# A change to a kernel

A Trainium2 kernel in Tile for eight cores. Each change is traced through the code before it is run; then its result is given, and at the end why.

## The inputs

From the reference program:

~~~python
kernel_name = 'mk_prb_d1_jaxref_r4_a3a1dd'
~~~

The reference program's inputs, by name, type and shape, before any split over the cores:

~~~text
L0_attn_x: bfloat16 [2, 2048, 256]
L0_attn_Wqk_t: bfloat16 [256, 256]
L0_attn_Wv_t: bfloat16 [256, 256]
L0_attn_Wo_t: bfloat16 [256, 256]
L0_attn_tau_t: bfloat16 [16, 1, 1]
L0_attn_Wqk_c: bfloat16 [256, 256]
L0_attn_Wv_c: bfloat16 [256, 256]
L0_attn_Wo_c: bfloat16 [256, 256]
L0_attn_tau_c: bfloat16 [8, 1, 1]
L0_attn_ln1_w: bfloat16 [256]
L0_attn_ln1_b: bfloat16 [256]
L0_attn_ln2_w: bfloat16 [256]
L0_attn_ln2_b: bfloat16 [256]
L0_attn_gamma1: bfloat16 [256]
L0_attn_gamma2: bfloat16 [256]
L0_ffn_router_W: bfloat16 [256, 8]
L0_ffn_router_b: bfloat16 [8]
L0_ffn_W1: bfloat16 [8, 256, 1024]
L0_ffn_b1: bfloat16 [8, 1024]
L0_ffn_W2: bfloat16 [8, 1024, 256]
L0_ffn_b2: bfloat16 [8, 256]
~~~

## The kernel

This version passes the check below.

~~~python
import concourse.bass as bass
import concourse.tile as tile
from concourse import mybir
from concourse.libnrt import logical_to_physical_core_id
from concourse.masks import make_identity
from concourse.kernels.custom_comms.operand import get_peer_info
dt = mybir.dt
BF, F32 = dt.bfloat16, dt.float32
A = mybir.AluOpType
AF = mybir.ActivationFunctionType
AX = mybir.AxisListType
EPS = 1e-5
ALL = [list(range(8))]
def input_shard_spec():
    head4 = ("core_b", "hbm")
    return {
        "L0_attn_x": ("core_a", None, None),
        "L0_attn_Wqk_t": (None, head4),
        "L0_attn_Wv_t": (None, head4),
        "L0_attn_tau_t": (head4, None, None),
    }
def kernel(tc, ins, outs):
    nc = tc.nc
    V, S, G, PE, SY = nc.vector, nc.scalar, nc.gpsimd, nc.tensor, nc.sync
    out = outs[0]
    x = ins["L0_attn_x"]
    from contextlib import ExitStack
    es = ExitStack()
    with es:
        cst = es.enter_context(tc.sbuf_pool(name="cst", bufs=1))
        wk = es.enter_context(tc.sbuf_pool(name="wk", bufs=2))
        ep = es.enter_context(tc.sbuf_pool(name="ep", bufs=7))
        wpl = es.enter_context(tc.sbuf_pool(name="wpl", bufs=6))
        dr = es.enter_context(tc.tile_pool(name="dram", bufs=1, space=bass.MemoryType.DRAM))
        sp_ = es.enter_context(tc.psum_pool(name="sps", bufs=3))
        op_ = es.enter_context(tc.psum_pool(name="ops", bufs=1))
        mp_ = es.enter_context(tc.psum_pool(name="mps", bufs=1))
        def chip(arm):
            rank = arm.logical % 8
            return rank, [type(arm.pa).from_phys(logical_to_physical_core_id(arm.logical - rank + r, arm.node_id_4),
                                                 node_id=arm.node_id_4) for r in range(8)]
        def ct(shape, dtype, name):
            return cst.tile(shape, dtype, name=name)
        wide = [True]
        def misc():
            if wide[0]:
                return sp_.tile([128, 1024], F32, name="sm", tag="s")[:, 0:512]
            return mp_.tile([128, 512], F32, name="misc", tag="misc")[:]
        def miscb():
            if wide[0]:
                return sp_.tile([128, 2048], BF, name="smb", tag="s")[:, 0:1024]
            return mp_.tile([128, 1024], BF, name="miscb", tag="misc")[:]
        es.enter_context(tc.manual_schedule(engines={mybir.EngineType.PE, mybir.EngineType.Activation}))
        S.preload_act_table_set("natural_log_exp_and_others")
        idf = ct([128, 128], F32, "idf")
        with tc.high_priority(offset=600):
            make_identity(nc, idf[:])
        idb = ct([128, 128], BF, "idb")
        with tc.high_priority(offset=600):
            G.tensor_copy(idb[:], idf[:])
        epst = ct([128, 1], F32, "epst")
        eps2 = ct([128, 1], F32, "eps2")
        with tc.high_priority(offset=600):
            G.memset(epst[:], EPS)
            G.memset(eps2[:], EPS * EPS + EPS)
        warm = ct([128, 512], BF, "warm")
        V.memset(warm[:], 0.0)
        snd = [ct([128, 1024], BF, f"snd{i}") for i in range(2)]
        snT = [ct([128, 16, 32], BF, f"snT{i}") for i in range(2)]
        pbat = PE.partition_id() // 4
        vp = V.partition_id() // 4
        vbat, vb4 = vp * 4, vp * 512
        xt = [ct([128, 4, 256], BF, f"xt{P}") for P in range(4)]
        xv = x.rearrange("b (P p q) d -> (b P) p q d", P=4, q=4)
        for q in (0, 2):
            SY.dma_start(out=xt[0][:, q:q + 2], in_=xv[0][:, q:q + 2])
        for P in range(1, 4):
            SY.dma_start(out=xt[P][:], in_=xv[P])
        tau4 = ct([128, 4], BF, "tau4")
        S.dma_start(out=tau4[:], in_=ins["L0_attn_tau_t"].rearrange("h a b -> (a b) h").broadcast_to([128, 4]))
        vec = [ct([4, 128], BF, f"vec{i}") for i in range(2)]
        for i, n in enumerate(("ln1_w", "ln1_b")):
            S.dma_start(out=vec[0][2 * i:2 * i + 2], in_=ins["L0_attn_" + n].rearrange("(k p) -> k p", p=128))
        wq = ct([128, 2, 64], BF, "wq")
        S.dma_start(out=wq[:], in_=ins["L0_attn_Wqk_t"].rearrange("(k p) c -> p k c", p=128))
        wv = ct([128, 2, 64], BF, "wv")
        S.dma_start(out=wv[:], in_=ins["L0_attn_Wv_t"].rearrange("(k p) c -> p k c", p=128))
        pid = SY.partition_id()
        xo = ct([128, 4, 256], BF, "xo")
        SY.dma_start(out=xo[:], in_=x.rearrange("b (P p q) d -> (b q) p P d", P=4, q=4)[bass.ds(pid % 4, 1)][0])
        for i, n in enumerate(("ln2_w", "ln2_b")):
            SY.dma_start(out=vec[1][2 * i:2 * i + 2], in_=ins["L0_attn_" + n].rearrange("(k p) -> k p", p=128))
        rw = ct([128, 2, 8], BF, "rw")
        SY.dma_start(out=rw[:], in_=ins["L0_ffn_router_W"].rearrange("(k p) c -> p k c", p=128))
        rb = ct([128, 8], BF, "rb")
        SY.dma_start(out=rb[:], in_=ins["L0_ffn_router_b"].rearrange("(o c) -> o c", o=1).broadcast_to([128, 8]))
        b1r = ct([64, 128], BF, "b1r")
        SY.dma_start(out=b1r[:], in_=ins["L0_ffn_b1"].rearrange("e (f p) -> (e f) p", p=128))
        b2 = ct([8, 256], BF, "b2")
        SY.dma_start(out=b2[:], in_=ins["L0_ffn_b2"][:, :])
        wqc = ct([128, 2, 256], BF, "wqc")
        SY.dma_start(out=wqc[:], in_=ins["L0_attn_Wqk_c"].rearrange("(k p) c -> p k c", p=128))
        wvc = ct([128, 2, 256], BF, "wvc")
        SY.dma_start(out=wvc[:], in_=ins["L0_attn_Wv_c"].rearrange("(k p) c -> p k c", p=128))
        woc = ct([128, 2, 256], BF, "woc")
        SY.dma_start(out=woc[:], in_=ins["L0_attn_Wo_c"].rearrange("(k p) c -> p k c", p=128))
        gam1 = ct([128, 256], BF, "gam1")
        SY.dma_start(out=gam1[:], in_=ins["L0_attn_gamma1"].rearrange("(o c) -> o c", o=1).broadcast_to([128, 256]))
        gam2 = ct([128, 256], BF, "gam2")
        SY.dma_start(out=gam2[:], in_=ins["L0_attn_gamma2"].rearrange("(o c) -> o c", o=1).broadcast_to([128, 256]))
        tauc = ct([128, 2], BF, "tauc")
        tcv = ins["L0_attn_tau_c"].rearrange("(v k) a b -> k (a b) v", k=4)
        for k in range(4):
            SY.dma_start(out=tauc[32 * k:32 * k + 32], in_=tcv[k].broadcast_to([32, 2]), allow_slow_non_contiguous=True)
        wo = ct([128, 4, 256], BF, "wo")
        G.memset(wo[:], 0.0)
        wov = ins["L0_attn_Wo_t"].rearrange("(R h d) c -> h d R c", h=4, d=16)
        for h in range(4):
            SY.dma_start(out=wo[32 * h:32 * h + 16], in_=wov[h])
        def busy(n):
            if not wt:
                wt.append(mp_.tile([128, 512], F32, name="misc", tag="misc"))
            for _ in range(n):
                PE.matmul(wt[0][:], lhsT=warm[:, 0:128], rhs=warm[:], start=True, stop=True)
        wt = []
        wps = misc()
        for _ in range(14):
            PE.matmul(wps, lhsT=warm[:, 0:128], rhs=warm[:], start=True, stop=True)
        def rsq(out_ap, in_ap, bias, scale=1.0):
            t = wk.tile([128, 4], F32, name="rsqt")
            n = in_ap.shape[1]
            S.activation(t[:, 0:n], in_ap, AF.Ln, bias=bias, scale=scale)
            S.activation(out_ap, t[:, 0:n], AF.Exp, scale=-0.5)
        behind = []
        def seq(op):
            with ExitStack() as order:
                if behind:
                    order.enter_context(tc.issue_after(behind[-1]))
                behind.append(op().ins)
        def moments(mv, xx, st=None, qs=range(4)):
            st = st or wk.tile([128, 4, 6], F32, name="st")
            for q in qs:
                V.bn_stats(st[:, q, :], xx[:, q, :])
            V.bn_aggr(mv[:, qs[0], :], st[:, qs[0], :])
            for q in qs[1:]:
                V.bn_aggr(mv[:, q, :], st[:, q, :])
        lnv = ct([128, 8], F32, "lnv")
        def vectors(i):
            pv = miscb()
            PE.transpose(pv[:, 0:4], vec[i][:], idb[0:4, 0:4])
            (V.tensor_copy if i else S.copy)(lnv[:, 4 * i:4 * i + 4], pv[:, 0:4])
        def lnc(i, k):
            return lnv[:, 2 * i + k:2 * i + k + 1]
        lb1 = ct([128, 2, 128], BF, "lb1")
        lb2 = ct([128, 2, 128], BF, "lb2")
        vb = ct([128, 64], F32, "vb")
        def vbias():
            pb = misc()
            for k in range(2):
                PE.matmul(pb[:, 0:64], lhsT=lb1[:, k, :], rhs=wv[:, k, :], start=(k == 0), stop=(k == 1))
            V.tensor_copy(vb[:], pb[:, 0:64])
        LT, RT, VA, LR = [], [], [], []
        for P in range(4):
            if P == 0:
                LR.append(None)
                LT.append(ct([128, 512], BF, "LT0"))
                RT.append(ct([128, 512], BF, "RT0"))
            else:
                LR.append(ct([128, 1024], BF, f"LR{P}"))
                LT.append(LR[P][:, 0:512])
                RT.append(LR[P][:, 512:1024])
            VA.append(ct([128, 4, 4, 32], BF, f"VA{P}"))
            with tc.high_priority(offset=500 if P < 1 else 0):
                G.memset(VA[P][:, :, :, 16:32], 1.0)
        Lx = [ct([128, 4, 4, 32], BF, f"Lx{i}") for i in range(2)]
        Rx = [ct([128, 4, 4, 32], BF, f"Rx{i}") for i in range(2)]
        for i in range(2):
            with tc.high_priority(offset=500):
                G.memset(Lx[i][:, :, :, 16:32], 0.0)
                G.memset(Rx[i][:, :, :, 16:32], 0.0)
                G.memset(Lx[i][:, :, :, 18:20], 1.0)
                G.memset(Rx[i][:, :, :, 16:18], 1.0)
        wp = ct([128, 2, 128], BF, "wp")
        def build_wp():
            stau = ct([128, 4], F32, "stau")
            G.tensor_scalar(stau[:], tau4[:], 1e-18, 0.5, op0=A.max, op1=A.mult)
            S.activation(stau[:], stau[:], AF.Ln)
            S.activation(stau[:], stau[:], AF.Exp, scale=0.5)
            vectors(0)
            for k in range(2):
                seq(lambda: V.scalar_tensor_tensor(
                    wp[:, k, 0:64].rearrange("p (h d) -> p h d", d=16),
                    wq[:, k, :].rearrange("p (h d) -> p h d", d=16), lnc(0, k),
                    stau[:].unsqueeze(2).broadcast_to([128, 4, 16]), op0=A.mult, op1=A.mult))
                G.tensor_scalar(wp[:, k, 64:128], wv[:, k, :], lnc(0, k), None, op0=A.mult)
            for k in range(2):
                S.copy(lb1[:, k, :], lnc(1, k).broadcast_to([128, 128]))
        mark = {}
        mvg = ct([128, 2, 4, 2], F32, "mvg")
        scg = ct([128, 2, 4], F32, "scg")
        def group():
            with tc.issue_after(mark[4]):
                for i, xx in enumerate((xt[3], xo)):
                    moments(mvg[:, i], xx)
            yield -2
            lv = wk.tile([128, 2, 4], F32, name="lv")
            S.activation(lv[:, 0, :], mvg[:, 0, :, 1], AF.Ln, bias=eps2[:], scale=1.0 + EPS)
            S.activation(lv[:, 1, :], mvg[:, 1, :, 1], AF.Ln, bias=epst[:])
            S.activation(scg[:], lv[:], AF.Exp, scale=-0.5)
        def prep(P):
            if P < 3:
                mv = wk.tile([128, 4, 2], F32, name="mv")
                if P == 2:
                    with tc.issue_after(mark[3]):
                        moments(mv, xt[P])
                else:
                    st = wk.tile([128, 4, 6], F32, name="st")
                    for q in range(4):
                        seq(lambda: V.bn_stats(st[:, q, :], xt[P][:, q, :]))
                        if P == 1 and q in (0, 1):
                            yield -1
                        if q:
                            seq(lambda: V.bn_aggr(mv[:, q - 1, :], st[:, q - 1, :]))
                    if P == 0:
                        next(p1)
                    seq(lambda: V.bn_aggr(mv[:, 3, :], st[:, 3, :]))
                yield -1
                sc = wk.tile([128, 4], F32, name="sc")
                rsq(sc[:], mv[:, :, 1], eps2[:], 1.0 + EPS)
            else:
                mv, sc = mvg[:, 0], scg[:, 0, :]
            z = wk.tile([128, 4, 256], BF, name="z")
            if P > 0:
                nm = wk.tile([128, 4], F32, name="nm")
                G.tensor_tensor(nm[:], mv[:, :, 0], sc[:], op=A.mult)
                G.tensor_scalar(nm[:], nm[:], -1.0, None, op0=A.mult)
            for q in range(4):
                if P in (1, 3) or (P == 2 and q > 1):
                    zi = G.tensor_scalar(z[:, q, :], xt[P][:, q, :], sc[:, q:q + 1], nm[:, q:q + 1], op0=A.mult, op1=A.add)
                elif P == 0:
                    seq(lambda: V.tensor_scalar(z[:, q, :], xt[P][:, q, :], mv[:, q, 0:1], sc[:, q:q + 1], op0=A.subtract, op1=A.mult))
                else:
                    zi = V.tensor_scalar(z[:, q, :], xt[P][:, q, :], mv[:, q, 0:1], sc[:, q:q + 1], op0=A.subtract, op1=A.mult)
                if P == 2 and q == 3:
                    mark[2] = zi.ins
            if P == 2:
                with tc.issue_after(mark[2]):
                    for i in range(2):
                        G.memset(snd[i][:], 0.0)
                        G.memset(snT[i][:], 0.0)
            yield -1
            if P == 0:
                zT = [wk.tile([128, 512], BF, name=f"zT{k}", bufs=1) for k in range(2)]
                pz = [miscb()[:, 0:512] for k in range(2)]
            else:
                zt = wk.tile([128, 2, 512], BF, name="zT")
                zT = [zt[:, k, :] for k in range(2)]
                pzz = miscb()
                pz = [pzz[:, 0:512], pzz[:, 512:1024]]
            for k in range(2):
                for q in range(4):
                    PE.transpose(pz[k][:, q * 128:q * 128 + 128], z[:, q, k * 128:k * 128 + 128], idb[:])
            with ExitStack() as order:
                if P == 1:
                    order.enter_context(tc.issue_after(mark[3]))
                if P == 0:
                    seq(lambda: V.tensor_copy(zT[0][:], pz[0]))
                    S.copy(zT[1][:], pz[1])
                else:
                    V.tensor_copy(zt[:].rearrange("p k t -> p (k t)"), pzz)
            yield 1
            pr = misc()
            for q in range(4):
                for k in range(2):
                    PE.matmul(pr[:, q * 128:q * 128 + 128], lhsT=zT[k][:, q * 128:q * 128 + 128], rhs=wp[:, k, :],
                              start=(k == 0), stop=(k == 1))
            prv = pr.rearrange("p (q c h d) -> p q c h d", q=4, c=2, h=4)
            L, R = Lx[P % 2], Rx[P % 2]
            do = seq if P == 0 else lambda op: op()
            do(lambda: V.tensor_copy(L[:, :, :, 0:16], prv[:, :, 0]))
            sq = wk.tile([128, 16, 16], F32, name="sq")
            Lv = L[:].rearrange("p q h d -> p (q h) d")
            Rv = R[:].rearrange("p q h d -> p (q h) d")
            if P < 1:
                S.copy(R[:, :, :, 0:16], prv[:, :, 0])
            else:
                V.tensor_copy(Rv[:, :, 0:16], Lv[:, :, 0:16])
            q2 = wk.tile([128, 16], F32, name="q2")
            do(lambda: V.tensor_tensor(sq[:], Lv[:, :, 0:16], Lv[:, :, 0:16], op=A.mult))
            do(lambda: V.tensor_reduce(q2[:], sq[:], axis=AX.X, op=A.add))
            do(lambda: V.tensor_scalar(Lv[:, :, 16], q2[:], -0.5, None, op0=A.mult))
            do(lambda: V.scalar_tensor_tensor(Lv[:, :, 17], q2[:], -0.5, Lv[:, :, 16], op0=A.mult, op1=A.subtract))
            ri = []
            do(lambda: ri.append(V.tensor_copy(Rv[:, :, 18:20], Lv[:, :, 16:18])) or ri[0])
            do(lambda: V.tensor_tensor(VA[P][:, :, :, 0:16], prv[:, :, 1],
                                       vb[:].rearrange("p (h d) -> p h d", h=4).unsqueeze(1).broadcast_to([128, 4, 4, 16]), op=A.add))
            if P == 1:
                mark[4] = ri[0].ins
            yield 2
            pl = miscb()
            pr_ = miscb() if P == 0 else pl[:, 512:1024]
            for q in range(4):
                PE.transpose(pl[:, q * 128:q * 128 + 128], L[:, q].rearrange("p h d -> p (h d)"), idb[:])
            for q in range(4):
                PE.transpose(pr_[:, q * 128:q * 128 + 128], R[:, q].rearrange("p h d -> p (h d)"), idb[:])
            if P < 1:
                S.copy(LT[P][:], pl[:, 0:512])
                seq(lambda: V.tensor_copy(RT[P][:], pr_[:, 0:512]))
                mark[3] = behind[-1]
            else:
                V.tensor_copy(LR[P][:], pl)
        qcb = ct([128, 256], F32, "qcb")
        vcb = ct([128, 2], F32, "vcb")
        wqc2 = ct([128, 2, 256], BF, "wqc2")
        wvc2 = ct([128, 2, 256], BF, "wvc2")
        ones = ct([128, 128], F32, "ones")
        i32 = ct([128, 32], F32, "i32")
        tcs = ct([128, 2], F32, "tcs")
        def tailw():
            vectors(1)
            yield 1
            for k in range(2):
                G.tensor_copy(lb2[:, k, :], lnc(3, k).broadcast_to([128, 128]))
            with tc.issue_after(mark[5]):
                for R4 in range(4):
                    G.tensor_mul(wo[:, R4, :], wo[:, R4, :], gam1[:])
            pb2 = misc()
            for k in range(2):
                PE.matmul(pb2[:, 0:256], lhsT=lb2[:, k, :], rhs=wqc[:, k, :], start=(k == 0), stop=(k == 1))
            V.tensor_copy(qcb[:], pb2[:, 0:256])
            yield 1
            pb3 = misc()
            for m in range(2):
                for k in range(2):
                    PE.matmul(pb3[:, m:m + 1], lhsT=wvc[:, k, m * 128:m * 128 + 128], rhs=lb2[:, k, 0:1],
                              start=(k == 0), stop=(k == 1))
            V.tensor_copy(vcb[:], pb3[:, 0:2])
            with tc.issue_after(mark[5]):
                for k in range(2):
                    G.tensor_scalar(wqc2[:, k, :], wqc[:, k, :], lnc(2, k), None, op0=A.mult)
                    G.tensor_scalar(wvc2[:, k, :], wvc[:, k, :], lnc(2, k), None, op0=A.mult)
                    G.tensor_mul(woc[:, k, :], woc[:, k, :], gam2[:])
            yield 1
            with tc.issue_after(mark[5]):
                G.tensor_scalar(tcs[:], tauc[:], 2048.0 ** -0.5, None, op0=A.mult)
                G.tensor_copy(i32[0:32, :], idf[0:32, 0:32])
                for k in range(1, 4):
                    G.tensor_copy(i32[32 * k:32 * k + 32, :], idf[32 * k:32 * k + 32, 32 * k:32 * k + 32])
                G.memset(ones[:], 0.0)
                for k in range(4):
                    G.memset(ones[32 * k:32 * k + 32, 32 * k:32 * k + 32], 1.0)
        NB, NO, SL = 16, 7, 64
        W1, W2 = ins["L0_ffn_W1"], ins["L0_ffn_W2"]
        xn = ct([128, 4, 256], F32, "xn")
        xnb = ct([128, 4, 256], BF, "xnb")
        xnT = ct([128, 2, 512], F32, "xnT")
        base = ct([128, 4, 256], F32, "base")
        gate = ct([128, 4], F32, "gate")
        posi = ct([128, 4], dt.int32, "posi")
        b1T = ct([128, NB, 8], F32, "b1T")
        exi = ct([128, NO], dt.int32, "exi")
        XD = dr.tile([NB * SL, 256], BF, name="XD")
        YD = dr.tile([NB * SL, 256], BF, name="YD")
        zer = ct([128, 256], BF, "zer")
        G.memset(zer[:], 0.0)
        XDv = XD[:].rearrange("(n p) d -> p n d", p=128)
        YDv = YD[:].rearrange("(n p) d -> n p d", p=128)
        zero_dma = SY.dma_start(out=XDv, in_=zer[:].unsqueeze(1).broadcast_to([128, NB // 2, 256])).ins
        xg = ct([128, NB // 2, 256], BF, "xg")
        xgT = ct([128, NB // 2, 2, 128], BF, "xgT")
        i8 = ct([128, 8], F32, "i8")
        rk = ct([128, 8], F32, "rk")
        triu = ct([128, 128], BF, "triu")
        oneb = ct([128, 128], BF, "oneb")
        rwf = ct([128, 2, 8], F32, "rwf")
        G.iota(i8[:], pattern=[[1, 8]], base=0, channel_multiplier=0, allow_small_or_imprecise_dtypes=True)
        G.iota(rk[:], pattern=[[-1, 8]], base=8, channel_multiplier=0, allow_small_or_imprecise_dtypes=True)
        G.memset(oneb[:], 1.0)
        G.affine_select(out=triu[:], in_=oneb[:], pattern=[[1, 128]], compare_op=A.is_gt, fill=0.0, base=0, channel_multiplier=-1)
        wtiles = {}
        worder = [(0, n) for n in range(2)]
        for n in range(0, 8 + NO + 2, 2):
            worder += [(1, m) for m in (n - 2, n - 1) if 0 <= m < 8 + NO]
            worder += [(0, m) for m in (n + 2, n + 3) if m < 8 + NO]
        wdone = min(i for i, (_, n) in enumerate(worder) if n >= 8)
        expert = {}
        def wload(which, n):
            w = wpl.tile([128, 2048], BF, name="w%d" % (which + 1), tag="w%d" % (which + 1))
            src = (W1.rearrange("e (k p) f -> e p k f", p=128), W2.rearrange("e (f p) c -> e p f c", p=128))[which]
            if n >= 8 and n not in expert:
                expert[n] = SY.value_load(exi[0:1, n - 8:n - 7], min_val=0, max_val=7)
            w = w[:].rearrange("p (k f) -> p k f", k=src.shape[2])
            SY.dma_start(out=w, in_=src[n] if n < 8 else src[bass.ds(expert[n], 1)][0])
            wtiles[which, n] = w
        def b3(ap):
            return ap.unsqueeze(2).broadcast_to([128, 4, 8])
        def b4(ap):
            return ap.unsqueeze(1).broadcast_to([128, 4, 8])
        gd = ct([128, 4, 8], F32, "gd")
        sel = ct([128, NO, 8], F32, "sel")
        def router():
            with tc.issue_after(mark[4]):
                V.tensor_copy(rwf[:], rw[:])
            nm = wk.tile([128, 4], F32, name="nm")
            G.tensor_tensor(nm[:], mvg[:, 1, :, 0], scg[:, 1, :], op=A.mult)
            G.tensor_scalar(nm[:], nm[:], -1.0, None, op0=A.mult)
            for q in range(4):
                G.tensor_scalar(xn[:, q, :], xo[:, q, :], scg[:, 1, q:q + 1], nm[:, q:q + 1], op0=A.mult, op1=A.add)
            mark[5] = G.tensor_copy(xnb[:], xn[:]).ins
            yield -1
            for k in range(2):
                pt = misc()
                for q in range(4):
                    PE.transpose(pt[:, q * 128:q * 128 + 128], xn[:, q, k * 128:k * 128 + 128], idf[:])
                V.tensor_copy(xnT[:, k, :], pt)
                yield 1
            lg = ct([128, 4, 8], F32, "lg")
            for q0_ in (0, 2):
                plg = misc()
                for q in (q0_, q0_ + 1):
                    for k in range(2):
                        PE.matmul(plg[:, q * 8:q * 8 + 8], lhsT=xnT[:, k, q * 128:q * 128 + 128], rhs=rwf[:, k, :],
                                  start=(k == 0), stop=(k == 1))
                V.tensor_tensor(lg[:, q0_:q0_ + 2, :], plg[:, q0_ * 8:q0_ * 8 + 16].rearrange("p (q e) -> p q e", e=8),
                                rb[:].unsqueeze(1).broadcast_to([128, 2, 8]), op=A.add)
                if q0_ == 0:
                    yield 1
            mx = ct([128, 4], F32, "mx")
            V.tensor_reduce(mx[:], lg[:], axis=AX.X, op=A.max)
            V.tensor_tensor(lg[:], lg[:], b3(mx[:]), op=A.subtract)
            sc8 = ct([128, 4, 8], F32, "sc8")
            V.scalar_tensor_tensor(sc8[:], lg[:], 0.0, b4(rk[:]), op0=A.is_ge, op1=A.mult)
            V.tensor_reduce(mx[:], sc8[:], axis=AX.X, op=A.max)
            oh = ct([128, 4, 8], F32, "oh")
            V.tensor_tensor(oh[:], sc8[:], b3(mx[:]), op=A.is_equal)
            ohb = ct([128, 4, 8], BF, "ohb")
            V.tensor_copy(ohb[:], oh[:])
            yield 1
            eg = ct([128, 4, 8], F32, "eg")
            S.activation(eg[:], lg[:], AF.Exp)
            gs = ct([128, 4], F32, "gs")
            V.tensor_reduce(gs[:], eg[:], axis=AX.X, op=A.add)
            V.reciprocal(gate[:], gs[:])
            V.tensor_tensor(gd[:], oh[:], b3(gate[:]), op=A.mult)
            pc = misc()
            for q in range(4):
                for q1_ in range(q + 1):
                    PE.matmul(pc[:, q * 8:q * 8 + 8], lhsT=(triu if q1_ == q else oneb)[:], rhs=ohb[:, q1_, :],
                              start=(q1_ == 0), stop=(q1_ == q))
            for q in range(4):
                PE.matmul(pc[:, 32:40], lhsT=oneb[:], rhs=ohb[:, q, :], start=(q == 0), stop=(q == 3))
            cm = ct([128, 5, 8], F32, "cm")
            V.tensor_copy(cm[:].rearrange("p a e -> p (a e)"), pc[:, 0:40])
            cnt = cm[:, 4, :]
            cum = [ct([128, 16], F32, f"cum{i}") for i in range(4)]
            for i in range(4):
                G.memset(cum[i][:, 0:8], 0.0)
            ext = cum[0][:, 8:16]
            V.tensor_scalar(ext, cnt, float(SL), None, op0=A.is_gt)
            for i in range(2, 8):
                V.scalar_tensor_tensor(ext, cnt, float(SL * i), ext, op0=A.is_gt, op1=A.add)
            for i, sh in enumerate((1, 2, 4)):
                V.tensor_tensor(cum[i + 1][:, 8:16], cum[i][:, 8:16], cum[i][:, 8 - sh:16 - sh], op=A.add)
            ob = cum[3][:, 7:16]
            exf = ct([128, NO], F32, "exf")
            t8 = ct([128, NO, 8], F32, "t8")
            V.tensor_tensor(t8[:], ob[:, 1:9].unsqueeze(1).broadcast_to([128, NO, 8]),
                            i8[:, 0:NO].unsqueeze(2).broadcast_to([128, NO, 8]), op=A.is_le)
            V.tensor_reduce(exf[:], t8[:], axis=AX.X, op=A.add)
            V.tensor_scalar(exf[:], exf[:], 7.0, None, op0=A.min)
            V.tensor_copy(exi[:], exf[:])
            V.tensor_tensor(sel[:], i8[:].unsqueeze(1).broadcast_to([128, NO, 8]),
                            exf[:].unsqueeze(2).broadcast_to([128, NO, 8]), op=A.is_equal)
            t4 = ct([128, 4, 8], F32, "t4")
            pk = ct([128, 4, 4], F32, "pk")
            V.tensor_tensor(t4[:], cm[:, 0:4, :], oh[:], op=A.mult)
            V.tensor_reduce(pk[:, 0, :], t4[:], axis=AX.X, op=A.add)
            V.tensor_tensor(t4[:], b4(ob[:, 0:8]), oh[:], op=A.mult)
            V.tensor_reduce(pk[:, 1, :], t4[:], axis=AX.X, op=A.add)
            V.tensor_tensor(t4[:], b4(i8[:]), oh[:], op=A.mult)
            V.tensor_reduce(pk[:, 2, :], t4[:], axis=AX.X, op=A.add)
            f1 = ct([128, 4], F32, "f1")
            V.tensor_scalar(f1[:], pk[:, 0, :], float(SL), None, op0=A.is_ge)
            g0 = ct([128, 4], F32, "g0")
            V.tensor_copy(g0[:], f1[:])
            for i in range(2, 8):
                V.scalar_tensor_tensor(f1[:], pk[:, 0, :], float(SL * i), f1[:], op0=A.is_ge, op1=A.add)
            bl = ct([128, 4], F32, "bl")
            V.scalar_tensor_tensor(bl[:], f1[:], 7.0, pk[:, 1, :], op0=A.add, op1=A.add)
            V.tensor_tensor(bl[:], bl[:], pk[:, 2, :], op=A.subtract)
            V.tensor_tensor(bl[:], bl[:], g0[:], op=A.mult)
            V.tensor_tensor(bl[:], bl[:], pk[:, 2, :], op=A.add)
            V.tensor_tensor(bl[:], bl[:], f1[:], op=A.subtract)
            V.scalar_tensor_tensor(bl[:], bl[:], float(SL), pk[:, 0, :], op0=A.mult, op1=A.add)
            V.tensor_copy(posi[:], bl[:])
            sync = mybir.DependencyInfo(mybir.DependencyClass.Sync, mybir.DependencyReason.DATA)
            sc_ = []
            for q in range(4):
                si = G.indirect_dma_start(out=XD[:], out_offset=bass.IndirectOffsetOnAxis(ap=posi[:, q:q + 1], axis=0),
                                          in_=xnb[:, q, :], in_offset=None).ins
                for o in sc_:
                    tc.declare_no_dep(si, o, reason="different rows")
                tc.add_manual_dep(si, zero_dma.name, sync, reason="rows are cleared first")
                sc_.append(si)
            rb_ = SY.dma_start(out=xg[:], in_=XDv).ins
            for si in sc_:
                tc.add_manual_dep(rb_, si.name, sync, reason="all rows are in place")
            with tc.issue_after(sc_[-1]):
                for P in range(4):
                    G.memset(fr[P][:], 0.0)
            for which, n in worder[wdone:]:
                wload(which, n)
        def router_b():
            pb1 = miscb()
            PE.transpose(pb1[:, 0:64], b1r[:], idb[0:64, 0:64])
            V.tensor_copy(b1T[:, 0:8, :].rearrange("p e f -> p (e f)"), pb1[:, 0:64])
            tb = ct([128, 8, 8], F32, "tb")
            for k in range(NO):
                V.tensor_tensor(tb[:], b1T[:, 0:8, :].rearrange("p e f -> p f e"),
                                sel[:, k:k + 1, :].broadcast_to([128, 8, 8]), op=A.mult)
                V.tensor_reduce(b1T[:, 8 + k, :], tb[:], axis=AX.X, op=A.add)
            yield 1
            pgt = misc()
            for q in range(4):
                PE.transpose(pgt[0:8, q * 128:q * 128 + 128], gd[:, q, :], idf[:])
            gT = ct([8, 512], BF, "gT")
            V.tensor_copy(gT[:], pgt[0:8, :])
            yield 1
            for q2_ in range(2):
                pbb = misc()
                for i in range(2):
                    q = 2 * q2_ + i
                    PE.matmul(pbb[:, i * 256:i * 256 + 256], lhsT=gT[:, q * 128:q * 128 + 128], rhs=b2[:], start=True, stop=True)
                V.tensor_tensor(base[:, 2 * q2_:2 * q2_ + 2, :].rearrange("p q d -> p (q d)"), pbb,
                                xo[:, 2 * q2_:2 * q2_ + 2, :].rearrange("p q d -> p (q d)"), op=A.add)
                yield 1
        def moe():
            for n0 in (0, 4):
                px = miscb()
                for n in range(4):
                    for k in range(2):
                        PE.transpose(px[:, (2 * n + k) * 128:(2 * n + k) * 128 + 128],
                                     xg[:, n0 + n, k * 128:k * 128 + 128], idb[:])
                V.tensor_copy(xgT[:, n0:n0 + 4].rearrange("p n k t -> p (n k t)"), px)
                yield 1
            hTs = {}
            def up(n):
                w1 = wtiles[0, n]
                hTs[n] = wk.tile([128, 8, SL], BF, name="hT", tag="hT", bufs=6)
                ph = misc()
                for f in range(8):
                    for k in range(2):
                        PE.matmul(ph[:, f * SL:f * SL + SL], lhsT=w1[:, k, f * 128:f * 128 + 128],
                                  rhs=xgT[:, n // 2, k, (n % 2) * SL:(n % 2) * SL + SL], start=(k == 0), stop=(k == 1))
                hb = wk.tile([128, 8, SL], BF, name="hb")
                V.tensor_tensor(hb[:], ph.rearrange("p (f t) -> p f t", f=8),
                                b1T[:, n, :].unsqueeze(2).broadcast_to([128, 8, SL]), op=A.add)
                V.tensor_scalar(hTs[n][:], hb[:], 0.0, None, op0=A.max)
            def down(p):
                py = misc()
                ns = [n for n in (2 * p, 2 * p + 1) if n < 8 + NO]
                for f in range(8):
                    for n in ns:
                        j = n % 2
                        PE.matmul(py[SL * j:SL * j + SL, 0:256], lhsT=hTs[n][:, f, :],
                                  rhs=wtiles[1, n][:, f, :], start=(f == 0), stop=(f == 7), tile_position=(0, SL * j))
                ys = wk.tile([128, 256], BF, name="ys", bufs=4)
                w = SL * len(ns)
                V.tensor_copy(ys[0:w, :], py[0:w, 0:256])
                G.dma_start(out=YDv[p][0:w], in_=ys[0:w, :])
            for n in range(8 + NO):
                up(n)
                yield 1
                if n % 2 == 0 and n > 0:
                    down(n // 2 - 1)
                    yield 1
            down(NO)
            yield 1
            for q in range(4):
                G.indirect_dma_start(out=yg[:, q, :], out_offset=None, in_=YD[:],
                                     in_offset=bass.IndirectOffsetOnAxis(ap=posi[:, q:q + 1], axis=0))
        yg = ct([128, 4, 256], BF, "yg")
        fr = [ct([128, 7, 256], BF, f"fr{P}") for P in range(4)]
        vT = ct([128, 2, 512], BF, "vT")
        gacc = ct([128, 64], F32, "gacc")
        V.memset(gacc[:], 0.0)
        TPAIRS = []
        TS = {pr_: ct([128, 4, 4, 4, 128], BF, "TS%d%d" % pr_) for pr_ in TPAIRS}
        Scur, Ecur, Ocur = {}, {}, {}
        steps = [(P, J) for P in range(4) for J in range(16) if (J // 4, P) not in TPAIRS]
        def emit_S(k, keep_warm=0):
            P, J = steps[k]
            JP, Jq = J // 4, J % 4
            s = [sp_.tile([128, 1024], F32, name="s", tag="s") for _ in range(2)]
            for _ in range(keep_warm):
                PE.matmul(s[0][:, 0:512], lhsT=warm[:, 0:128], rhs=warm[:], start=True, stop=True)
            for h in (2, 0, 3, 1):
                PE.matmul(s[h // 2][:, (h % 2) * 512:(h % 2) * 512 + 512],
                          lhsT=LT[JP][32 * h:32 * h + 32, Jq * 128:Jq * 128 + 128],
                          rhs=RT[P][32 * h:32 * h + 32, :], start=True, stop=True, tile_position=(32 * h, 0))
            Scur[k] = s
        def emit_exp(k):
            e = [ep.tile([128, 1024], BF, name="e", tag="e") for _ in range(2)]
            for i in range(2):
                S.activation(e[i][:], Scur[k][i][:], AF.Exp)
            Ecur[k] = e
        def emit_AV(k):
            P, J = steps[k]
            JP, Jq = J // 4, J % 4
            first = k == 0 or steps[k - 1][0] != P
            last = k == len(steps) - 1 or steps[k + 1][0] != P
            if first:
                Ocur[P] = op_.tile([128, 512], F32, name="O", tag="O")
            O = Ocur[P]
            src = [(Pi, b) for Pi in range(P) if (Pi, P) in TPAIRS for b in range(4)] if first else []
            for h in range(4):
                PE.matmul(O[32 * h:32 * h + 32, :], lhsT=VA[JP][:, Jq, h, :],
                          rhs=Ecur[k][h // 2][:, (h % 2) * 512:(h % 2) * 512 + 512],
                          start=first, stop=last and not src, tile_position=(0, 32 * h))
            stored[P].extend(src)
            m = len(stored[P]) if last else min(len(stored[P]), 1)
            for i in range(m):
                Pi, b = stored[P].pop(0)
                for h in range(4):
                    PE.matmul(O[32 * h:32 * h + 32, :], lhsT=VA[Pi][:, b, h, :],
                              rhs=TS[(Pi, P)][:, b, h].rearrange("p q j -> p (q j)"),
                              start=False, stop=last and i == m - 1, tile_position=(0, 32 * h))
        stored = {P: [] for P in range(4)}
        def emit_T(k, half):
            P, J = steps[k]
            JP, Jq = J // 4, J % 4
            tp = miscb()
            for h in range(2):
                for b in range(4):
                    PE.transpose(tp[:, (4 * h + b) * 128:(4 * h + b) * 128 + 128],
                                 Ecur[k][half][:, h * 512 + b * 128:h * 512 + b * 128 + 128], idb[:])
            for h in range(2):
                V.tensor_copy(TS[(P, JP)][:, :, 2 * half + h, Jq, :],
                              tp[:, 512 * h:512 * h + 512].rearrange("p (b j) -> p b j", b=4))
        def finish(P, rcs):
            oT = wk.tile([128, 16, 32], F32, name="oT")
            V.transpose(oT[:].rearrange("p n d -> p (n d)"), Ocur[P][:])
            rcp = wk.tile([128, 16], F32, name="rcp")
            V.reciprocal(rcp[:], oT[:, :, 16])
            V.tensor_tensor(snT[P % 2][:, :, 0:16], oT[:, :, 0:16], rcp[:].unsqueeze(2).broadcast_to([128, 16, 16]), op=A.mult)
            tr = V.transpose(snd[P % 2][:, bass.ds(vb4, 512)], snT[P % 2][:].rearrange("p n d -> p (n d)"))
            rc = ct([128, 2, 4, 128], BF, f"rc{P}")
            with tc.collective(replica_groups=ALL, shared_outs=[rc[:]], sems=1) as cc:
                (sem,) = cc.sems
                cc.remote_dma_broadcast_einops(rc[:].rearrange("p b r c -> p (b r) c"), snd[P % 2][:], remote_sem=sem, rearrange="R p (S t) -> S p R t")
                cc.wait_inc(sem, 16, acquire=[rc[:]])
            yield -5
            if P == 3:
                busy(11)
                with tc.issue_after(tr.ins):
                    for q in range(4):
                        V.scalar_tensor_tensor(base[:, q, :], yg[:, q, :], gate[:, q:q + 1], base[:, q, :],
                                               op0=A.mult, op1=A.add)
            px = misc()
            for r in range(4):
                PE.matmul(px[:, 0:256], lhsT=rc[:, bass.ds(pbat, 1), r, :].rearrange("p o c -> p (o c)"), rhs=wo[:, r, :],
                          start=(r == 0), stop=(r == 3))
            if P == 3:
                busy(8)
            x1 = wk.tile([128, 256], F32, name="x1")
            x1s[P] = x1
            V.tensor_tensor(x1[:], px[:, 0:256], xn[:, P, :], op=A.add)
            st = wk.tile([128, 6], F32, name="st2")
            mv = wk.tile([128, 2], F32, name="mv2")
            V.bn_stats(st[:], x1[:])
            V.bn_aggr(mv[:], st[:])
            sc = wk.tile([128, 1], F32, name="sc2")
            yield 2
            rsq(sc[:], mv[:, 1:2], epst[:])
            z2 = wk.tile([128, 256], BF, name="z2")
            V.tensor_scalar(z2[:], x1[:], mv[:, 0:1], sc[:], op0=A.subtract, op1=A.mult)
            if P < 3:
                V.tensor_tensor(base[:, P, :], base[:, P, :], x1[:], op=A.add)
            yield -1
            pt = miscb()
            for k in range(2):
                PE.transpose(pt[:, k * 128:k * 128 + 128], z2[:, k * 128:k * 128 + 128], idb[:])
            z2T = wk.tile([128, 2, 128], BF, name="z2T")
            V.tensor_copy(z2T[:].rearrange("p k t -> p (k t)"), pt[:, 0:256])
            yield 1
            pq = misc()
            for k in range(2):
                PE.matmul(pq[:, 0:256], lhsT=z2T[:, k, :], rhs=wqc2[:, k, :], start=(k == 0), stop=(k == 1))
            qf = wk.tile([128, 256], BF, name="qf")
            V.tensor_tensor(qf[:], pq[:, 0:256], qcb[:], op=A.add)
            def values():
                for m in range(2):
                    for k in range(2):
                        PE.matmul(pq[:, 256 + m * 128:384 + m * 128], lhsT=wvc2[:, k, m * 128:m * 128 + 128], rhs=z2T[:, k, :],
                                  start=(k == 0), stop=(k == 1))
                for m in range(2):
                    V.tensor_scalar(vT[:, m, P * 128:P * 128 + 128], pq[:, 256 + m * 128:384 + m * 128], vcb[:, m:m + 1], None,
                                    op0=A.add)
            yield 1
            pg = pq
            for m in range(2):
                for k in range(4):
                    c0 = m * 128 + 32 * k
                    PE.matmul(pg[32 * k:32 * k + 32, m * 32:m * 32 + 32], lhsT=qf[:, c0:c0 + 32], rhs=qf[:, c0:c0 + 32],
                              start=True, stop=True, tile_position=(0, 32 * k))
            gi = V.tensor_tensor(gacc[:], gacc[:], pg[:, 0:64], op=A.add)
            last_gram.append(gi.ins)
            values()
            if P == 3:
                busy(7)
        last_gram, x1s = [], {}
        lanes = []
        def add(prio, g, ready, isprep=False, npe=0):
            lanes.append([prio, ready, g, isprep, npe])
            lanes.sort(key=lambda t: t[0])
        def stage(ln, k):
            try:
                if ln[0] <= 5:
                    with tc.high_priority(offset=40):
                        d = next(ln[2])
                else:
                    d = next(ln[2])
                ln[1] = k + abs(d)
                return d
            except StopIteration:
                lanes.remove(ln)
                return 0
        def advance(k, force=False):
            for ln in list(lanes):
                if ln[4] and ln[1] <= k:
                    ln[4] -= 1
                    stage(ln, k)
                    break
            for ln in list(lanes):
                if not ln[4] and (ln[1] <= k or (force and ln[3])):
                    if stage(ln, k) >= 0:
                        return
        p0, p1 = prep(0), prep(1)
        def first(g):
            with tc.high_priority(offset=400):
                next(g, None)
        first(p0)
        first(p0)
        first(p1)
        with tc.high_priority(offset=400):
            build_wp()
        first(p0)
        with tc.high_priority(offset=300):
            vbias()
        first(p1)
        busy(2)
        first(p0)
        first(p1)
        busy(4)
        first(p0)
        emit_S(0)
        wt.clear()
        for which, n in worder[:wdone]:
            wload(which, n)
        wide[0] = False
        next(p1)
        add(1, p1, 0, True)
        p2 = prep(2)
        next(p2)
        add(2, p2, 0, True, 1)
        add(2.5, group(), 1, npe=2)
        add(3, prep(3), 4, True, 1)
        add(5, router(), 5, npe=1)
        add(6, tailw(), 9)
        moe_added = False
        NS = len(steps)
        for k in range(NS):
            P, J = steps[k]
            emit_exp(k)
            if k + 1 < NS:
                need = max(steps[k + 1][0], steps[k + 1][1] // 4)
                while any(l[3] and l[0] <= need for l in lanes):
                    advance(k, force=True)
                emit_S(k + 1)
            advance(k)
            if k >= NS - 4 and not lanes:
                busy(3)
            emit_AV(k)
            if not moe_added and not any(l[0] == 5 for l in lanes) and k > 6:
                add(6, router_b(), k + 1)
                add(7, moe(), max(k, 23))
                moe_added = True
            while k == NS - 1 and any(l[0] > 5 for l in lanes):
                advance(k + 64)
            if k == NS - 1 or steps[k + 1][0] != P:
                add(-1, finish(P, None), k)
        wide[0] = True
        k = NS
        while lanes:
            advance(k)
            k += 1
        with tc.issue_after(last_gram[-1]):
            V.tensor_tensor(base[:, 3, :], base[:, 3, :], x1s[3][:], op=A.add)
        gr = ct([128, 8, 64], F32, "gr")
        with tc.collective(replica_groups=ALL, shared_outs=[gr[:]], sems=1) as cc:
            (sem,) = cc.sems
            cc.remote_dma_broadcast_einops(gr[:], gacc[:], remote_sem=sem, repeat="R p f -> S p R f")
            cc.wait_inc(sem, 16, acquire=[gr[:]])
        Gm = ct([128, 64], F32, "Gm")
        V.tensor_reduce(Gm[:], gr[:, bass.ds(vbat, 4), :].rearrange("p r f -> p f r"), axis=AX.X, op=A.add)
        Gd = ct([128, 2, 32], F32, "Gd")
        V.tensor_tensor(Gd[:], Gm[:].rearrange("p (g d) -> p g d", d=32), i32[:].unsqueeze(1).broadcast_to([128, 2, 32]), op=A.mult)
        pqd = misc()
        PE.matmul(pqd[:, 0:64], lhsT=ones[:], rhs=Gd[:].rearrange("p g d -> p (g d)"), start=True, stop=True)
        busy(8)
        u = ct([128, 2, 32], F32, "u")
        V.scalar_tensor_tensor(u[:].rearrange("p g d -> p (g d)"), Gm[:], -2.0, pqd[:, 0:64], op0=A.mult, op1=A.add)
        V.tensor_tensor(u[:], u[:], tcs[:].unsqueeze(2).broadcast_to([128, 2, 32]), op=A.mult)
        um = ct([128, 2], F32, "um")
        V.tensor_reduce(um[:], u[:], axis=AX.X, op=A.min)
        us = ct([128, 2], F32, "us")
        for m in range(2):
            S.activation(u[:, m, :], u[:, m, :], AF.Exp, bias=um[:, m:m + 1], scale=-1.0, accum_out=us[:, m:m + 1])
        ur = ct([128, 2], F32, "ur")
        V.reciprocal(ur[:], us[:])
        ab = ct([128, 2, 32], BF, "ab")
        V.tensor_tensor(ab[:], u[:], ur[:].unsqueeze(2).broadcast_to([128, 2, 32]), op=A.mult)
        T = ct([128, 2, 256], BF, "T")
        for m in range(2):
            pT = misc()
            for k in range(4):
                sl = slice(32 * k, 32 * k + 32)
                PE.matmul(pT[sl, 0:256], lhsT=ab[sl, m, :], rhs=woc[sl, m, :],
                          start=True, stop=True, tile_position=(32 * k, 32 * k))
            if m:
                S.copy(T[:, m, :], pT[:, 0:256])
            else:
                V.tensor_copy(T[:, m, :], pT[:, 0:256])
        fin = ct([128, 4, 256], BF, "fin")
        for P in range(4):
            pf = misc()
            for m in range(2):
                PE.matmul(pf[:, 0:256], lhsT=vT[:, m, P * 128:P * 128 + 128], rhs=T[:, m, :], start=(m == 0), stop=(m == 1))
            V.tensor_tensor(fin[:, P, :], pf[:, 0:256], base[:, P, :], op=A.add)
        ov = out.rearrange("b (P p q) d -> P b p q d", P=4, q=4)
        for P in range(0, 4, 2):
            (SY if P else S).dma_start(out=ov[P:P + 2, 0][:, :, 0].rearrange("P p d -> p P d"), in_=fin[:, P:P + 2])
        with tc.collective(replica_groups=ALL, shared_outs=[t[:] for t in fr], sems=4) as cc:
            for arm in tc.SwitchCoreId([mybir.EngineType.Pool]):
                rank, pas = chip(arm)
                peer = get_peer_info(arm.pa, pas[0])
                for P in range(4 if rank else 0):
                    cc.remote_dma(fr[P][:, rank - 1, :], fin[:, P, :], remote_sem=cc.sems[P],
                                  pid=peer.peer_pid, routing_id=peer.peer_routing_id, dma_engine_mask=peer.peer_dma_mask)
                if rank == 0:
                    cc.wait_entry_barrier(synchronizes=[])
                    total = sum(bin(get_peer_info(pa, pas[0]).peer_dma_mask).count("1") for pa in pas[1:])
                    for P in range(4):
                        cc.wait_inc(cc.sems[P], total, acquire=[fr[P][:]])
        for P in range(4):
            SY.dma_start(out=ov[P, 0][:, 1:4], in_=fr[P][:, 0:3])
            S.dma_start(out=ov[P, 1], in_=fr[P][:, 3:7])
~~~

## The check

Each version is built for the chip and then run in the instruction-level simulator with its race detector on. The run must end, and the outputs must be finite and agree with the reference within bounds. A version can fail by a data race, a semaphore race, a deadlock, NaN or inf, wrong values, a read of memory that it has not written, or a refusal by the build. The simulator fills memory that was never written with NaN and refuses most reads of bytes that still belong to an earlier tile. Tile gives a tile its slot at its first write; tiles of one tag take their slots in the order in which the code first writes them, while other ready work may be reordered; a deadlock over slots is found when the kernel is built.

## Change 1, to the kernel above

~~~diff
--- before.py
+++ after.py
@@ -290,12 +290,9 @@
             do(lambda: V.tensor_reduce(q2[:], sq[:], axis=AX.X, op=A.add))
             do(lambda: V.tensor_scalar(Lv[:, :, 16], q2[:], -0.5, None, op0=A.mult))
             do(lambda: V.scalar_tensor_tensor(Lv[:, :, 17], q2[:], -0.5, Lv[:, :, 16], op0=A.mult, op1=A.subtract))
-            ri = []
-            do(lambda: ri.append(V.tensor_copy(Rv[:, :, 18:20], Lv[:, :, 16:18])) or ri[0])
+            do(lambda: V.tensor_copy(Rv[:, :, 18:20], Lv[:, :, 16:18]))
             do(lambda: V.tensor_tensor(VA[P][:, :, :, 0:16], prv[:, :, 1],
                                        vb[:].rearrange("p (h d) -> p h d", h=4).unsqueeze(1).broadcast_to([128, 4, 4, 16]), op=A.add))
-            if P == 1:
-                mark[4] = ri[0].ins
             yield 2
             pl = miscb()
             pr_ = miscb() if P == 0 else pl[:, 512:1024]
@@ -308,7 +305,9 @@
                 seq(lambda: V.tensor_copy(RT[P][:], pr_[:, 0:512]))
                 mark[3] = behind[-1]
             else:
-                V.tensor_copy(LR[P][:], pl)
+                li = V.tensor_copy(LR[P][:], pl)
+                if P == 1:
+                    mark[4] = li.ins
         qcb = ct([128, 256], F32, "qcb")
         vcb = ct([128, 2], F32, "vcb")
         wqc2 = ct([128, 2, 256], BF, "wqc2")
@@ -763,7 +762,7 @@
         p2 = prep(2)
         next(p2)
         add(2, p2, 0, True, 1)
-        add(2.5, group(), 1, npe=2)
+        add(2.5, group(), 3, npe=2)
         add(3, prep(3), 4, True, 1)
         add(5, router(), 5, npe=1)
         add(6, tailw(), 9)
~~~

### Trace

1. The diff, hunk by hunk.
 - Hunk 1 drops the list `ri` in `prep`, keeps the copy into `Rv[:, :, 18:20]`, and removes the assignment of `mark[4]` after the projection stage of `prep(1)`.
 - Hunk 2 names the final copy into `LR[P]` `li`, and for P == 1 sets `mark[4] = li.ins`.
 - Hunk 3 changes the `ready` value of the `group()` lane from 1 to 3; `npe=2` stays. The buffers `group` writes are `mvg` (by `moments`) and `scg` (by the last Exp). No shape, pool tag, bank or semaphore changes.

2. Is the kept copy the same instruction? `do` for P == 0 is `seq`, which calls `op().ins`; the lambda now returns the `tensor_copy` result directly, as the old one did through `ri[0]`. Same operands, same order. Hunk 1's copy is equivalent.

3. Who reads `mark[4]`? `group` at its first stage and `router` at its first stage, both through `tc.issue_after(mark[4])`. It is now written only when `prep(1)` runs its last stage, so a missing key is the suspicion.
 Stages of `p1` before the loop: yield 1 inside `prep(0)` (`next(p1)`), yields 2, 3 and 4 by the three `first(p1)` calls, and yield 5 (`yield 1`, after the zT copy) by `next(p1)`. It enters lanes with ready 0. `p2` has made its moments and enters with ready 0, npe 1.

4. Loop by hand. `advance` first gives one npe lane a stage, then one lane whose npe is 0.
 - k=0: `steps[1]` is (0,1), need 0, no forcing. First loop: `p2` drops npe to 0, makes z, yields -1, ready 1. Second loop: `p1` makes its projection, yields 2, ready 2.
 - k=1: `group` has ready 3, prep(3) 4, router 5, so the first loop finds none. Second loop: `p1` is not ready; `p2` transposes, yields 1, ready 2.
 - k=2: the first loop finds none. Second loop: `p1` runs its last stage, sets `mark[4]`, ends and is removed; the return value 0 ends `advance`.
 - k=3: `steps[4]` is (0,4), need 1, and `p1` is gone, so nothing is forced. `group` runs its first stage with `mark[4]` present. The key suspicion closes at k=2's `mark[4] = li.ins`.

5. What does that stage leave behind? `group` writes `mvg`, then `yield -2`, and `ln[1] = k + abs(d)` gives ready 3 + 2 = 5, npe 1. `scg` is not yet written. In the same k=3, `p2` makes its projection and gets ready 5.

6. Does anything need `scg` before k=5? The lane `add(3, prep(3), 4, True, 1)` has ready 4 and npe 1.
 At k=4 the first loop visits `p2` (npe 0, skipped), `group` (npe 1, ready 5 > 4, skipped), then prep(3): npe 1, ready 4 <= 4. It is staged.
 For P == 3 the code takes `mv, sc = mvg[:, 0], scg[:, 0, :]` and issues `G.tensor_tensor(nm[:], mv[:, :, 0], sc[:], op=A.mult)`, then four `G.tensor_scalar` calls with `sc[:, q:q + 1]`. All five read `scg`.

7. Could another line have written `scg` earlier? The only writer is `S.activation(scg[:], lv[:], AF.Exp, scale=-0.5)` after `group`'s yield. It is emitted at k=5, when `group` becomes ready and precedes the router in the first loop. The tile comes from `cst` with no memset.
 Dependencies follow the order in which instructions are traced, so the k=4 reads carry no read-after-write edge to the k=5 write; the write is instead ordered behind them. The reads meet a tile with no first write, hence no slot contents of its own.

8. Cross-check with the old numbers: `group` at k=1 got ready 3, ran its second stage at k=3, and prep(3) at k=4 read a written `scg`. The old margin was one step; the new ready of 3 moves the write to k=5, past the reader.

9. Remaining places: `router`'s first stage cannot precede k=6, because `group` takes the k=5 npe turn and router is after it; its read of `scg[:, 1, :]` follows the write. The later `mark[4]` on V, an ordering edge behind the LR copy, precedes `moments` in traced order and makes no cycle by itself.

10. Forecast: the missing key does not occur, but prep(3) reads `scg` one step before its only writer is emitted, on every schedule. That should be met first as a read of never-written memory. If such a read were let through, NaN would spread through z, but the refusal of the read comes first.

Verdict before the run: it reads memory that it has not written, or goes out of bounds (chance of passing: 3 in 100).

### Result

The version read memory that it had not written, or went out of bounds.

~~~text
concourse.bass_interp.WorkerFailure: Worker process crashed during simulation: 1 (exit code 1), 2 (exit code 1), 3 (exit code 1), 4 (exit code 1), 5 (exit code 1), 6 (exit code 1), 7 (exit code 1), 8 (exit code 1)
Worker 1 raised RuntimeError: Attempt to read data for sbuf tensor scg_241 (id: 55) accessed memory that's uninitialized
(The other workers' errors are in this exception's `raised`, and on stderr.)
~~~

## Trying a fix

Steps 5 to 8 found this fault. The tensor `scg_241` that worker 1 reports is `scg`: prep(3) reads it at k=4, while `group` writes it at k=5 after `yield -2`. The ready value 3 must stay, since `mark[4]` is set at k=2. A repair must make `group` return by k=4.

~~~diff
--- before.py
+++ after.py
@@ -203,5 +203,5 @@
                 for i, xx in enumerate((xt[3], xo)):
                     moments(mvg[:, i], xx)
-            yield -2
+            yield -1
             lv = wk.tile([128, 2, 4], F32, name="lv")
             S.activation(lv[:, 0, :], mvg[:, 0, :, 1], AF.Ln, bias=eps2[:], scale=1.0 + EPS)
~~~

`group` runs at k=3 and gets ready 4; at k=4 its priority 2.5 takes the npe turn before prep(3), so `scg` is written. prep(3) builds z at k=5 and the router starts at k=6, both after that write. From there prep(3) keeps stages at k=6, 7 and 9, before `LR3` is needed. Tile counts do not change. The remaining risk is an ordering cycle, as the Ln calls now wait for moments behind the `LR1` copy; none appears in the code. Chance of passing: 90 in 100.

The patched version passed the check.

The run confirms that the patch cures the fault: `scg` is written before `prep(3)` reads it. All of the change stays and no ordering edge is added, but `group`'s two stages now stand one step apart, not two. The patched version was not run on a chip. "A repair must make `group` return by k=4" is false: a `ready` of 5 in `add(3, prep(3), 4, True, 1)` would also put the read after the write. "The ready value 3 must stay" is too strict too: a lower value meets `group` before `mark[4]` exists, but a value of 4 with `yield -1` would run `group` at k=4 and k=5, and `prep(3)` only at k=6.

## Why change 1 failed

A lane may run once its `ready` count comes up (a forced prep lane even sooner), and `ready` says nothing about what the lane reads. The rule comes from `advance`; only the counts kept `prep(3)` behind the write before the change.

The result on a chip would be wrong too (not run): `z` for `xt[3]` would be scaled by whatever bytes lay in `scg`.

The trace in hindsight. The forecast before the first run was right, and steps 4 to 7 decided it: their step counts hold, as do the five reads and the old counts in step 8.

Step 4 has one false sentence: "then one lane whose npe is 0". The code returns only on `if stage(ln, k) >= 0`, so a lane that yields a negative number lets the next ready lane run as well. Nothing shifts here: at k=0 `p1` yields 2, at k=1 `p2` yields 1, at k=2 `p1` ends with 0, at k=3 `p2` yields 2.

Step 1 is incomplete as well: `group` also writes the work tiles `st`, inside `moments`, and `lv`; neither bears on the fault.

To carry over. When a change moves the start step of a generator lane, recount the step at which each of its later stages is emitted and compare it with every lane that reads the tile those stages write.
